# A change to a kernel

A Trainium2 kernel in raw Bass. Each change is traced through the code before it is run; then its result is given, and at the end why.

## The inputs

From the reference program:

~~~python
kernel_name = 'mk_prb_d1_jaxref_r8_91dd50'
~~~

The reference program's inputs, by name, type and shape:

~~~text
L0_attn_u: float32 [8, 512, 128]
L0_attn_W_in: float32 [128, 812]
L0_attn_W_out: float32 [256, 128]
L0_attn_dt_bias: float32 [4]
L0_attn_B_bias: float32 [4, 128]
L0_attn_C_bias: float32 [4, 128]
L0_attn_B_norm_w: float32 [128]
L0_attn_C_norm_w: float32 [128]
L0_attn_D: float32 [4]
L0_ffn_w_router: float32 [8, 128]
L0_ffn_w_up: float32 [8, 512, 128]
L0_ffn_b_up: float32 [8, 512]
L0_ffn_w_down: float32 [8, 128, 512]
L0_ffn_b_down: float32 [8, 128]
~~~

## The kernel

This version passes the check below. Parts that the changes do not touch are left out, as marked.

~~~python
import math
from contextlib import ExitStack
import concourse.bass as bass
from concourse import mybir
ALU = mybir.AluOpType
ACT = mybir.ActivationFunctionType
AX_X = mybir.AxisListType.X
F32 = mybir.dt.float32
F16 = mybir.dt.float16
I32 = mybir.dt.int32
P = 128
B, L, DM = 8, 512, 128
T = B * L // P
TB = L // P
NH, HD = 4, 64
DI = NH * HD
NA = 32
NE = 8
U = 512
UC = U // P
RB = 2 * P
XB = 2 * B * L // RB + NE
XBPAD = XB + 4
XT, XPAD = XB * RB // P, XBPAD * RB // P
BP1 = 4
EPS = 1e-5
A_FLOOR = 1e-4
C_B, C_C, C_UB, C_UC, C_DT, C_A, C_TRAP, C_ANG, C_RT = 0, 128, 256, 260, 264, 268, 272, 276, 308
NP1 = C_RT + NE
NP2 = 2 * DI
TWO_PI_HI = 6.28125
TWO_PI_LO = 2 * math.pi - TWO_PI_HI
NEVER = -1e30
R_DIFF, R_CHOSEN, R_ALL = 12, 13, 35
ROUND = 1.5 * 2.0 ** 23
def build(nc, x, w_in, cols, rows, w_out, w_up, b_up, w_dn, b_dn, out):
    xv = x.rearrange("(b t p) d -> b p t d", t=TB, p=P)
# ... lines 38 to 41 left out
    with ExitStack() as ctx:
# ... lines 43 to 46 left out
        bank = [ctx.enter_context(nc.psum_tensor(f"bank{n}", [P, 512], F32)) for n in range(8)]
        ident = sb("ident", [P, P])
        upper = sb("upper", [P, P])
        ones = sb("ones", [P, P])
# ... lines 51 to 53 left out
        before = sb("before", [P, P])
# ... lines 55 to 74 left out
        nw = rowp[:, 0:2 * P]
# ... lines 76 to 80 left out
        x_all = sb("x_all", [P, T * P])
        xh = sb("xh", [P, (T + 1) * P], F16)
        xl = sb("xl", [P, (T + 1) * P], F16)
        proj = sb("proj", [P, (T + 1) * NP1 + 2 * P])
        cs = sb("cs", [P, (T + 1) * 2 * P])
# ... lines 86 to 89 left out
        bc0 = sb("bc0", [P, T])
        r_bc = sb("r_bc", [P, 2, T + 2])
        r_t = sb("r_t", [P, 2, T + 2])
        TH = T * NH
        dt_all, adt, beta, omega, gg = (sb(n, [P, TH + NH]) for n in ("dt_all", "adt", "beta", "omega", "gg"))
# ... lines 95 to 102 left out
        sidx = sb("sidx", [P, 2, 4], I32)
        junk = sb("junk", [P, 2, P])
        bcn = sb("bcn", [P, 2 * P])
        kq = sb("kq", [P, 2, 2 * NH * P])
        rp = sb("rp", [P, 4, 2 * NH * NA])
# ... lines 108 to 114 stand in the diff
        mm = sb("mm", [P, NH * P])
        zt = sb("zt", [P, DI])
        xs_raw = sb("xs_raw", [P, 2, DI])
        sz = sb("sz", [P, 2, DI])
        xg = sb("xg", [P, 2, DI])
        xw = sb("xw", [P, 2, DI])
# ... lines 121 to 134 stand in the diff
        turned = bank[7][:, 0:RB].bitcast(F16)
        hf = sb("hf", [P, 2, 2 * RB])
        hh = sb("hh", [P, 2, 2, UC, RB], F16)
        yb = kq[:, 1, :].rearrange("p (b n) -> p b n", n=P)
        gb = [hf[:, q, :].rearrange("p (t k n) -> p t k n", t=2, k=2) for q in range(2)]
        hh32 = hh[:, :, :, :, :].rearrange("p a b c n -> p (a b c n)").bitcast(F32)
        stage = [hf[:, :, :].rearrange("p a n -> p (a n)"), hh32[:, 0:1024], hh32[:, 1024:2048], rp[:, :, :].rearrange("p a n -> p (a n)"), kq[:, 1, :]]
        NST = len(stage)
        y1, y2, y3, yg = (sb(n, [P, DI]) for n in ("y1", "y2", "y3", "yg"))
        ygt = sb("ygt", [P, DI])
        S = {n: sem(n) for n in (
# ... lines 146 to 161 stand in the diff
        el_in = [sem(f"el_in{n}") for n in range(TB)]
        block = ctx.enter_context(nc.Block())
        def tok(ap, n):
            return ap.unsqueeze(2).to_broadcast([P, NH, n])
# ... lines 166 to 174 left out
        def _(sp):
            sp.dma_start(wf[:, 0:2 * P], w_in[:, 0:2 * P]).then_inc(S["wf_in"], 16)
            sp.dma_start(wf[:, C_DT:], w_in[:, 2 * P:]).then_inc(S["wf_in"], 16)
            for b in range(B):
                sp.dma_start(x_all[:, b * 512:(b + 1) * 512].rearrange("p (t d) -> p t d", t=TB), xv[b]).then_inc(S["x_in"], 16)
            sp.wait_ge(S["zeros"], 1)
            sp.dma_start(xg_dram.rearrange("(c p r) d -> p c (r d)", p=P, r=4), zeros.unsqueeze(1).to_broadcast([P, XPAD // 4, 8 * P])
                         ).then_inc(S["xg_zeroed"], 16)
            sp.wait_ge(S["pads"], 1)
            sp.dma_start(ell_dram[TH:TH + TB * NH, :], zero4[:, :]).then_inc(S["pad_out"], 16)
            sp.wait_ge(S["ellt_sb"], 1)
            sp.dma_start(ell_dram[0:TH, :], ellt[:, :]).then_inc(S["ell_out"], 16)
            sp.wait_ge(S["ell_out"], 16)
            sp.wait_ge(S["pad_out"], 16)
            ell_t = ell_dram.rearrange("(t h) p -> t (h p)", h=NH)
            for j in range(TB):
                sp.dma_start(el[:, j, :], ell_t[j, :].partition_broadcast(P)).then_inc(el_in[j], 16)
            def prefetch(first, last):
                with sp.Fori(first, last) as i:
                    for j in range(TB):
                        sp.wait_ge(S["e_masked"], i * TB + (j + 1))
                        sp.dma_start(el[:, j, :], ell_t[bass.ds(i * TB + (TB + j), 1), :].rearrange("o n -> (o n)").partition_broadcast(P)
                                     ).then_inc(el_in[j], 16)
            def load_piece(n):
                src = w_up if n < TB else w_dn
                sp.dma_start(stage[n % NST], src[:, (n % TB) * 1024:(n % TB + 1) * 1024]).then_inc(w_raw[n % NST], 16)
            for n in range(3):
                load_piece(n)
            prefetch(0, BP1)
            for n in range(3, 2 * TB):
                if n < NST:
                    sp.wait_ge(S["intra_mm"], BP1 * TB + 1)
                    sp.wait_ge(S["kq_ready"], BP1 * TB + 1)
                else:
                    sp.wait_ge(S["wx_lo"], n - NST + 1)
# ... lines 210 to 212 left out
            sp.wait_ge(S["sent"], BP1 * TB + 2)
            sp.wait_ge(S["wx_lo"], 2 * TB)
            for g in range(2):
                sp.dma_start(xgb[:, 4 * g:4 * g + 4, :], xgv[g]).then_inc(S[f"xg_in{g}"], 16)
            with sp.Fori(0, XT // 8) as i:
                for g in range(2):
                    sp.wait_ge(S["x_t"], i * 4 + (2 * g + 2))
                    sp.dma_start(xgb[:, 4 * g:4 * g + 4, :], xgv[bass.ds(i * 2 + (2 + g), 1)].rearrange("o p t d -> (o p) t d")).then_inc(S[f"xg_in{g}"], 16)
# ... lines 221 to 235 stand in the diff
                             ao_view[:, bass.ds(i * TB, TB), 0:P]).then_inc(S["stored"], 16)
            sp.wait_ge(S["stored"], 16 * B)
        @block.gpsimd
        def _(pool):
            pl = nc.gpsimd
            for name in ("xc_made", "y_out0", "y_out1"):
                pool.sem_inc(S[name], 1)
            for name in ("gelu", "y_copied", "rows_low", "y_a"):
                pool.sem_inc(S[name], 1)
            pool.sem_inc(S["down_mm"], 2)
            pool.sem_inc(S["combine2"], 3)
            pool.sem_inc(S["sent"], 2)
            pl.memset(ident[:, :], 0.0).then_inc(S["const_zero"], 1)
            pl.memset(upper[:, :], 1.0).then_inc(S["const_zero"], 1)
            pl.memset(shift[:, :], 0.0).then_inc(S["const_zero"], 1)
            pl.memset(wrap[:, :], 0.0).then_inc(S["const_zero"], 1)
            pl.memset(ones[:, :], 1.0).then_inc(S["const_zero"], 1)
            pool.wait_ge(S["const_zero"], 5)
            pl.affine_select(out=ident[:, :], in_=ident[:, :], compare_op=ALU.not_equal, fill=1.0, base=0,
# ... lines 255 to 261 left out
            pl.memset(zeros, 0.0).then_inc(S["zeros"], 1)
            pl.affine_select(out=before[:, :], in_=ones[:, :], compare_op=ALU.is_gt, fill=0.0, base=0,
                             pattern=[[1, P]], channel_multiplier=-1).then_inc(S["const_made"], 1)
            pl.iota(tile_row[:, :], pattern=[[1, XBPAD]], base=0, channel_multiplier=0, allow_small_or_imprecise_dtypes=True).then_inc(S["iotas"], 1)
            pl.iota(full_row[:, :], pattern=[[RB, T]], base=0, channel_multiplier=0, allow_small_or_imprecise_dtypes=True).then_inc(S["iotas"], 1)
            pl.iota(first_row[:, :], pattern=[[-1, NE]], base=NE, channel_multiplier=0, allow_small_or_imprecise_dtypes=True).then_inc(S["iotas"], 1)
            pool.wait_ge(S["const_made"], 5)
            pl.tensor_copy(ident16[:, :], ident[:, :]).then_inc(S["ident_low"], 1)
            pl.memset(sel[:, :], 0.0).then_inc(S["bd_made"], 1)
            pl.memset(bds[:, :], 0.0).then_inc(S["bd_made"], 1)
            pool.wait_ge(S["bd_made"], 2)
            for p in (0, 32):
                pl.memset(sel[p:p + 1, :], 1.0).then_inc(S["bd_made"], 1)
                pool.dma_start(bds[p:p + 1, :], b_dn.rearrange("(o n) -> o n", o=1)).then_inc(S["bd_in"], 16)
            pool.wait_ge(S["bd_made"], 4)
            pl.memset(zero4[:, :], 0.0).then_inc(S["pads"], 1)
            pl.memset(xh[:, T * P:], 0.0).then_inc(S["pads"], 1)
            pl.memset(xl[:, T * P:], 0.0).then_inc(S["pads"], 1)
            pl.memset(proj[:, T * NP1:], 0.0).then_inc(S["pads"], 1)
            pl.memset(cs[:, T * 2 * P:], 0.0).then_inc(S["pads"], 1)
            pl.memset(ss[:, :, T:], 0.0).then_inc(S["pads"], 1)
# ... lines 283 to 289 stand in the diff
            def recurrence(first, last, moves):
                with pool.Fori(first, last) as i:
                    for j in range(TB):
                        n = i * TB + j
                        if j in (1, 2):
                            pool.wait_ge(S["st_made"], i * 3 + j + 1)
                            pl.tensor_tensor(heads(std[:, :]), heads(st[:, (j - 1) % 2, :]), tok(cd[:, bass.ds(i * (TB * NH) + j * NH, NH)], HD), ALU.mult
                                             ).then_inc(S["st_decayed"], 1)
                        pool.wait_ge(S["e_exp"], n + 1)
                        pool.wait_ge(el_in[(j + 1) % TB], (i + (1 if j < TB - 1 else 2)) * 16)
                        pool.wait_ge(S["x_copied"], i * TB + (j + 1) + 1)
                        pl.tensor_tensor(heads(xc[:, j % 2, :]), heads(xs_raw[:, j % 2, :]), tok(coef[:, bass.ds(i * (TB * NH) + j * NH, NH)], HD), ALU.mult
                                         ).then_inc(S["xc_made"], 1)
# ... lines 303 to 308 stand in the diff
                    pool.sem_inc(S["sent"], 1)
                if j:
                    arrived(j - 1)
                pool.wait_ge(S["staged"], 2 * (i * TB + (j + 1)))
                pl.tensor_tensor(sx[:, j % 2, :, 1, :], junk[:, :, :], sx[:, j % 2, :, 0, :], ALU.subtract).then_inc(S["rows_low"], 1)
                pool.wait_ge(S["rows_low"], i * TB + (j + 2))
                pool.sem_inc(S["go"], 1)
# ... lines 316 to 321 left out
            def fetch_results(par, n):
                pool.wait_ge(S["idx_made"], n + 1)
                pool.wait_ge(S["combine2"], 2 * n + 1)
                pool.sem_inc(S["go"], 1)
                for t in range(2):
                    for k in range(2):
                        pool.indirect_dma_start(gb[par][:, t, k, :], None, yg_dram,
# ... lines 329 to 334 stand in the diff
                pool.wait_ge(S[f"y_out{g}"], 16 * (XT // 8) + 1)
            pool.wait_ge(S["h_lo"], 2 * (XB + 2))
            fetch_results(0, 0)
# ... lines 338 to 352 stand in the diff
            act.dma_start(bu[:, :], b_up).then_inc(S["bu_in"], 16)
            act.wait_ge(S["cross_mm"], 1)
            sc.copy(wf[:, C_UB:C_DT], bank[0][:, 0:2 * NH]).then_inc(S["cross_copied"], 1)
            sc.copy(kappa[:, :], bank[1][:, 0:NH]).then_inc(S["cross_copied"], 1)
            act.wait_ge(S["ln_chain"], 6)
            sc.activation(ln_t[:, :], ve[:, :], ACT.Sqrt).then_inc(S["ln_sqrt"], 1)
            def high(i, j):
                act.wait_ge(S["xn_t"], i * TB + (j + 1))
                sc.copy(xh[:, bass.ds(i * 512 + j * P, P)], bank[j % 2][:, 0:P]).then_inc(S["xh_made"], 1)
            def project_out(i, j):
                act.wait_ge(S["proj_mm"], i * TB + (j + 1))
                ps = bank[2 + j % 2]
                sc.copy(proj[:, bass.ds(i * (TB * NP1) + j * NP1, NP1)], ps[:, 0:NP1]).then_inc(S["proj_out"], 1)
                act.wait_ge(S["sq_done"], 2 * (i * TB + j) + 1)
                for c in range(2):
                    sc.activation(junk[:, c, :], ps[:, c * P:(c + 1) * P], ACT.Square,
                                  accum_out=ss[:, c, bass.ds(i * TB + j, 1)]).then_inc(S["sq_done"], 1)
            with act.Fori(0, B) as i:
# ... lines 371 to 376 left out
            sc.activation(r_t[:, :, :], ss[:, :, :], ACT.Sqrt).then_inc(S["small_act"], 1)
            act.wait_ge(S["small"], 4)
            sc.activation(e8[:, :, :], q8[:, :, :], ACT.Exp).then_inc(S["small_act"], 1)
            pr = proj[:, 0:T * NP1].rearrange("p (t n) -> p t n", t=T)
            trap = pr[:, :, C_TRAP:C_TRAP + NH]
            sc.activation(beta[:, 0:TH].rearrange("p (t h) -> p t h", h=NH), trap, ACT.Exp, scale=-1.0).then_inc(S["small_act"], 1)
            sc.activation(omega[:, 0:TH].rearrange("p (t h) -> p t h", h=NH), trap, ACT.Exp).then_inc(S["small_act"], 1)
            act.wait_ge(S["ell_mm"], 1)
            sc.copy(ell[:, 0:TH], bank[5][:, 0:TH]).then_inc(S["small_act"], 1)
            sc.activation(expell[:, 0:TH], bank[5][:, 0:TH], ACT.Exp).then_inc(S["small_act"], 1)
            sc.mul(nell[:, 0:TH], bank[5][:, 0:TH], -1.0).then_inc(S["small_act"], 1)
            sc.activation(cd[:, 0:TH], bank[6][:, 0:TH], ACT.Exp).then_inc(S["small_act"], 1)
            act.wait_ge(S["ellt_mm"], 1)
            sc.copy(ellt[:, :], bank[7][:, 0:P]).then_inc(S["ellt_sb"], 1)
            act.wait_ge(S["small"], 25)
            sc.activation(dece[:, :], dece[:, :], ACT.Exp).then_inc(S["small_act"], 1)
# ... lines 393 to 407 stand in the diff
                e.then_inc(S["e_exp"], 1)
            def norms(at, rb, rc):
                sc.activation(bcn[:, 0:P], proj[:, at(C_B)], ACT.Copy, scale=rb)
                sc.activation(bcn[:, P:], proj[:, at(C_C)], ACT.Copy, scale=rc).then_inc(S["b_norm"], 1)
            def zx_out(par, n):
                act.wait_ge(S["zx_mm"], n + 1)
                ps = bank[0]
                sc.activation(zt[:, :], ps[:, 0:DI], ACT.Tanh, scale=0.5).then_inc(S["z_tanh"], 1)
                sc.copy(xs_raw[:, par, :], ps[:, DI:2 * DI]).then_inc(S["x_copied"], 1)
            def kq_out(n):
                act.wait_ge(S["kq_tr"], n + 1)
                sc.copy(kqt[:, 0, :], bank[2][:, :]).then_inc(S["kt_copied"], 1)
                sc.copy(kqt[:, 1, :], bank[3][:, :]).then_inc(S["qt_copied"], 1)
            act.wait_ge(S["small"], 40)
            norms(lambda c: slice(c, c + P), r_bc[:, 0, 0:1], r_bc[:, 1, 0:1])
            act.wait_ge(S["e_masked"], 1)
# ... lines 424 to 429 left out
            def recurrence(first, last, moves):
              with act.Fori(first, last) as i:
                for j in range(TB):
                    t, nxt = i * TB + j, i * TB + (j + 1)
                    if j:
                        act.wait_ge(S["inter_mm"], i * 3 + j)
                        act.wait_ge(S["y_b"], t + 1)
# ... lines 437 to 441 left out
                    act.wait_ge(S["sz_made"], nxt + 1)
                    act.wait_ge(S["xg_made"], t + 1)
                    act.wait_ge(S["xw_made"], t + 1)
# ... lines 445 to 457 left out
            def stage_rows(i, j):
                act.wait_ge(S["sent"], i * TB + (j + 1))
                act.wait_ge(S["rows_low"], i * TB + (j + 1))
                for t in range(2):
                    n = i * 8 + (2 * j + t)
                    sc.activation(junk[:, t, :], x_all[:, bass.ds(n * P, P)], ACT.Identity,
                                  bias=nmr[:, bass.ds(n, 1)], scale=rstd[:, bass.ds(n, 1)]).then_inc(S["rows_made"], 1)
# ... lines 465 to 470 left out
            def stage_places(i, j):
                i = i - BP1
                act.wait_ge(gath[j % 2], i * 128 + (64 * (j // 2) + 64))
                for t in range(2):
                    n = i * 8 + (2 * j + t)
                    sc.activation(x_all[:, bass.ds(n * P, P)], gb[j % 2][:, t, 0, :], ACT.Copy, scale=gate[:, 0, bass.ds(n, 1)]).then_inc(S["combine1"], 1)
                places((j + 1) % 2, i * TB + (j + 1), bass.ds(i * 16 + (j + 1) * 4, 4))
            recurrence(0, BP1, stage_rows)
            act.wait_ge(S["sent"], BP1 * TB + 2)
            for n in range(2 * TB):
                act.wait_ge(w_raw[n % NST], 16 * (n // NST + 1))
                sc.copy(piece(n, 0), by_chunk(stage[n % NST])).then_inc(S["wx_hi"], 1)
            def copy_rows(par, n):
                act.wait_ge(S["x_t"], n + 1)
                sc.copy(xgt[:, par, :, :], turned.rearrange("p (q n) -> p q n", q=2)).then_inc(S["xg_copied"], 1)
            def gelus(par, n, b):
                for half in range(2):
# ... lines 488 to 490 left out
                    for c in range(UC // 2):
                        g = sc.activation(hf[:, half, c * RB:(c + 1) * RB], up_banks[par][half][:, c * RB:(c + 1) * RB], ACT.Gelu,
                                          bias=bu[:, 2 * half + c:][:, bass.ds(b, 1)])
# ... lines 494 to 502 left out
            with act.Fori(0, XB // 8) as i:
                for k in range(8):
                    copy_rows((k + 1) % 2, i * 8 + (k + 3))
                    at = bias_at(bass.ds(i * 8 + (k + 2), 1))
                    act.wait_ge(S["down_mm"], i * 8 + (k + 3))
                    sc.copy(y1[:, :].rearrange("p (t n) -> p t n", t=2), bank[1][:, :].rearrange("p (t q n) -> p t q n", t=2, q=2)[:, :, 1, :]).then_inc(S["y_lo"], 1)
                    gelus(k % 2, i * 8 + (k + 2), at)
            places(0, 0, slice(0, 4))
            recurrence(BP1, B, stage_places)
# ... lines 512 to 519 stand in the diff
            v.tensor_tensor(cross[:, 2 * NH:], bb_t, cb_t, ALU.mult).then_inc(S["cross_made"], 1)
            dve.wait_ge(S["wf_in"], 32)
            dve.wait_ge(S["cross_copied"], 1)
            v.tensor_copy(wh[:, :], wf[:, :]).then_inc(S["w_hi"], 1)
            dve.wait_ge(S["w_hi"], 1)
            v.tensor_tensor(wl[:, :], wf[:, :], wh[:, :], ALU.subtract).then_inc(S["w_lo"], 1)
            dve.wait_ge(S["rows_in"], 16)
# ... lines 527 to 530 left out
            dve.wait_ge(S["x_in"], 16 * B)
            with dve.Fori(0, B) as i:
                for j in range(TB):
                    v.bn_stats(stats[:, bass.ds(i * 24 + j * 6, 6)], x_all[:, bass.ds(i * 512 + j * P, P)]).then_inc(S["stats_done"], 1)
# ... lines 535 to 538 left out
            v.tensor_tensor(nmr[:, :], me, mo, ALU.subtract).then_inc(S["ln_chain"], 1)
# ... lines 540 to 558 left out
            dve.wait_ge(S["ln_chain"], 12)
            def normalise(i, j):
                v.tensor_scalar(xn[:, j, :], x_all[:, bass.ds(i * 512 + j * P, P)], rstd[:, bass.ds(i * TB + j, 1)], nmr[:, bass.ds(i * TB + j, 1)],
                                ALU.mult, ALU.add).then_inc(S["xn_made"], 1)
            def low(i, j):
# ... lines 564 to 591 stand in the diff
                count[0] += 1
                return count[0]
            def after(n):
                dve.wait_ge(S["small"], n)
            dve.wait_ge(S["pads"], 15)
            dve.wait_ge(S["b8"], 2)
            dve.wait_ge(S["sq_done"], 2 * T + 1)
            pr = proj[:, 0:T * NP1].rearrange("p (t n) -> p t n", t=T)
            n = step(v.tensor_scalar(ss[:, :, :], ss[:, :, :], 1.0 / P, EPS, ALU.mult, ALU.add))
            n = step(v.tensor_tensor(v8[:, :, :], pr[:, :, C_DT:C_DT + 2 * NH], bias8[:, :].unsqueeze(1).to_broadcast([P, T, 2 * NH]), ALU.add))
# ... lines 602 to 714 left out
            rstep(v.tensor_tensor(tmp.rearrange("p t e -> p (t e)").rearrange("p (e t) -> p e t", e=NE), ut[:, :, T - 1:T].to_broadcast([P, NE, T]),
                                  full_row[:, :].unsqueeze(1).to_broadcast([P, NE, T]), ALU.is_gt))
            rstep(v.tensor_reduce(rt_tiles[:, :], tmp.rearrange("p t e -> p (t e)").rearrange("p (e t) -> p e t", e=NE), AX_X, ALU.add))
            rstep(v.tensor_tensor_scan(rt_end[:, :], ones[:, 0:NE], rt_tiles[:, :], 0.0, ALU.mult, ALU.add))
            rstep(v.tensor_tensor(rt_start[:, :], rt_end[:, :], rt_tiles[:, :], ALU.subtract))
            te_ = rp[:, :, :].rearrange("p a n -> p (a n)")[:, 0:XBPAD * NE].rearrange("p (s e) -> p s e", e=NE)
            rstep(v.tensor_tensor(te_, tile_row[:, :].unsqueeze(2).to_broadcast([P, XBPAD, NE]), rt_end[:, :].unsqueeze(1).to_broadcast([P, XBPAD, NE]), ALU.is_ge))
            ts_ = rp[:, :, :].rearrange("p a n -> p (a n)")[:, XBPAD * NE:XBPAD * (NE + 1)]
            rstep(v.tensor_reduce(ts_, te_, AX_X, ALU.add))
            rstep(v.tensor_scalar(tile_expert[:, :], ts_, NE - 1.0, float(U), ALU.min, ALU.mult))
            rstep(v.tensor_scalar(tile_bias[:, :], ts_, NE - 1.0, float(UC), ALU.min, ALU.mult))
            rstep(v.tensor_tensor(cnt[:, :], upto[:, :], cnt[:, :], ALU.subtract))
            rstep(v.scalar_tensor_tensor(out=et, in0=rt_start[:, :].unsqueeze(2).to_broadcast([P, NE, T]), scalar=float(RB), in1=et, op0=ALU.mult, op1=ALU.add))
            rstep(v.tensor_tensor(lg2, bank[2][:, 0:T * NE].rearrange("p (t e) -> p t e", e=NE), cnt[:, :].rearrange("p (e t) -> p t e", e=NE), ALU.add))
            for k, oh in enumerate((oh1, oh2)):
# ... lines 730 to 757 stand in the diff
                k4 = kq[:, par, :].rearrange("p (q h n) -> p q h n", q=2, h=NH)
                b4 = kq_bias.rearrange("p (q h n) -> p q h n", q=2, h=NH)
                for q in range(2):
                    s = v.tensor_tensor(k4[:, q], bcn[:, q * P:(q + 1) * P].unsqueeze(1).to_broadcast([P, NH, P]), b4[:, q], ALU.add)
                    s.then_inc(S["kq_biased"], 1)
                dve.wait_ge(S["kq_biased"], 2 * n + 2)
                x1, x2 = k4[:, :, :, 0:NA], k4[:, :, :, NA:2 * NA]
                r = [rp[:, k, :].rearrange("p (q h n) -> p q h n", q=2, h=NH) for k in range(4)]
                c, s = (cv[:, k, :].rearrange("p (h n) -> p h n", h=NH).unsqueeze(1).to_broadcast([P, 2, NH, NA]) for k in range(2))
# ... lines 767 to 771 left out
                v.tensor_tensor(x1, r[0], r[1], ALU.subtract).then_inc(S["kq_first"], 1)
                v.tensor_tensor(x2, r[2], r[3], ALU.add).then_inc(S["kq_ready"], 1)
            dve.wait_ge(S["cos_made"], B + 1)
            rope(slice(0, 2 * P), 0, 0)
            def recurrence(first, last, extra):
              with dve.Fori(first, last) as i:
                for j in range(TB):
# ... lines 779 to 782 left out
                    dve.wait_ge(S["x_copied"], nxt + 1)
                    v.scalar_tensor_tensor(out=sz[:, par, :], in0=zt[:, :], scalar=1.0, in1=bank[0][:, 0:DI], op0=ALU.add, op1=ALU.mult).then_inc(S["sz_made"], 1)
                    xr = heads(xs_raw[:, par, :])
                    v.tensor_tensor(heads(xg[:, par, :]), xr, tok(gg[:, hs], HD), ALU.mult).then_inc(S["xg_made"], 1)
                    v.tensor_tensor(heads(xw[:, par, :]), xr, tok(ge[:, hs], HD), ALU.mult).then_inc(S["xw_made"], 1)
                    dve.wait_ge(S["w_mm"], i * 3 + min(j, 3) + 1)
                    rope(bass.ds((i * (TB * 2 * P) + (j + 1) * 2 * P), 2 * P), 1 - par, nxt)
                    dve.wait_ge(S["s_mm"], nxt)
                    dve.wait_ge(S["e_exp"], nxt + 1)
                    dve.wait_ge(S["intra_mm"], t + 1)
                    v.tensor_tensor(mm[:, :], bank[4][:, :], em[:, par, :], ALU.mult).then_inc(S["m_made"], 1)
                    if j < 3:
                        dve.wait_ge(S["w_mm"], i * 3 + (j + 1) + 1)
                        if j == 0:
                            v.tensor_copy(st[:, 0, :], bank[6][:, 0:DI]).then_inc(S["st_made"], 1)
                        else:
                            dve.wait_ge(S["st_decayed"], i * 2 + j)
                            v.tensor_tensor(st[:, j % 2, :], std[:, :], bank[6][:, 0:DI], ALU.add).then_inc(S["st_made"], 1)
# ... lines 801 to 803 left out
                        v.tensor_tensor(y2[:, :], bank[5][:, 0:DI], xc[:, par, :], ALU.add).then_inc(S["y_b"], 1)
# ... lines 805 to 808 left out
                        v.tensor_tensor(y2[:, :], y1[:, :], y3[:, :], ALU.add).then_inc(S["y_b"], 1)
# ... lines 810 to 813 left out
            def combine(i, j):
                i = i - BP1
                dve.wait_ge(gath[j % 2], i * 128 + (64 * (j // 2) + 64))
                for t in range(2):
                    at = bass.ds(i * (8 * P) + (2 * j + t) * P, P)
                    dve.wait_ge(S["combine1"], i * 8 + (2 * j + t + 1))
                    v.scalar_tensor_tensor(out=x_all[:, at], in0=gb[j % 2][:, t, 1, :], scalar=gate[:, 1, bass.ds(i * 8 + (2 * j + t), 1)], in1=x_all[:, at],
                                           op0=ALU.mult, op1=ALU.add).then_inc(S["combine2"], 1)
            recurrence(0, BP1, lambda i, j: None)
            dve.wait_ge(S["bd_in"], 32)
            dve.wait_ge(S["intra_mm"], BP1 * TB + 1)
            dve.wait_ge(S["sent"], BP1 * TB + 2)
# ... lines 826 to 829 left out
            v.tensor_tensor(bd[32:33, :], bds[32:33, :], bd[32:33, :], ALU.subtract).then_inc(S["bd_made"], 1)
            for n in range(2 * TB):
                dve.wait_ge(S["wx_hi"], n + 1)
                v.tensor_tensor(piece(n, 1), by_chunk(stage[n % NST]), piece(n, 0), ALU.subtract).then_inc(S["wx_lo"], 1)
            def split_hidden(par, n):
                if not isinstance(n, int):
                    dve.wait_ge(S["down_mm"], n + 1)
                for half in range(2):
# ... lines 838 to 842 left out
                    v.tensor_tensor(l, f, h, ALU.subtract).then_inc(S["h_lo"], 1)
            def results(k, n):
                dve.wait_ge(S["y_lo"], n + 1)
                v.tensor_tensor(yb[:, 2 * k:2 * k + 2, :], y1[:, :].rearrange("p (t n) -> p t n", t=2),
                                bank[1][:, :].rearrange("p (t q n) -> p t q n", t=2, q=2)[:, :, 0, :], ALU.add).then_inc(S["y_copied"], 1)
            split_hidden(0, 0)
            split_hidden(1, 1)
            with dve.Fori(0, XB // 8) as i:
                for k in range(8):
                    if k % 2 == 0:
                        dve.wait_ge(S[f"y_out{k // 2 % 2}"], i * 32 + (k // 4) * 16 + 1)
                    results(k % 4, i * 8 + k)
                    split_hidden(k % 2, i * 8 + (k + 2))
# ... lines 856 to 871 stand in the diff
            te.matmul(bank[0][:, NH:2 * NH], wct, cross[:, NH:2 * NH], start=True, stop=True)
            te.matmul(bank[1][:, 0:NH], ones[:, :], cross[:, 2 * NH:], start=True, stop=True).then_inc(S["cross_mm"], 1)
            pe.wait_ge(S["w_lo"], 1)
            pe.wait_ge(S["cross_copied"], 2)
            def three(ps, at, cols):
                te.matmul(ps, xh[:, at], wh[:, cols], start=True, stop=False)
                te.matmul(ps, xh[:, at], wl[:, cols], start=False, stop=False)
                return te.matmul(ps, xl[:, at], wh[:, cols], start=False, stop=True)
            def turn(i, j):
                pe.wait_ge(S["xn_made"], i * TB + (j + 1))
                if j >= 2:
                    pe.wait_ge(S["xl_made"], i * TB + (j - 1) + 1)
                else:
                    pe.wait_ge(S["xl_made"], i * TB + 1)
                te.transpose(bank[j % 2][:, 0:P], xn[:, j, :], ident[:, :]).then_inc(S["xn_t"], 1)
            def project(i, j):
                pe.wait_ge(S["xl_made"], i * TB + (j + 1) + 1)
                pe.wait_ge(S["sq_done"], 2 * (i * TB + max(j - 1, 0)) + 1)
                three(bank[2 + j % 2][:, 0:NP1], bass.ds(i * 512 + j * P, P), slice(0, NP1)).then_inc(S["proj_mm"], 1)
            with pe.Fori(0, B) as i:
# ... lines 892 to 897 left out
            te.matmul(bank[5][:, 0:TH], upper[:, :], adt[:, 0:TH], start=True, stop=True)
            te.matmul(bank[6][:, 0:TH], ones[:, :], adt[:, 0:TH], start=True, stop=True).then_inc(S["ell_mm"], 1)
            te.matmul(bank[4][:, 0:TH], shift[:, :], omega[:, 0:TH], start=True, stop=False)
            te.matmul(bank[4][:, 0:TH], wrap[:, :], omega[:, NH:TH + NH], start=False, stop=True).then_inc(S["ell_mm"], 1)
            pe.wait_ge(S["small_act"], 5)
            te.transpose(bank[7][:, 0:P], ell[:, 0:TH], ident[:, :]).then_inc(S["ellt_mm"], 1)
            pe.wait_ge(S["route"], R_CHOSEN)
# ... lines 905 to 917 stand in the diff
                pe.wait_ge(S["kq_ready"], n + 1)
                pe.wait_ge(S["kq_first"], n + 1)
                pe.wait_ge(S["qt_copied"], n)
                for q in range(2):
                    for h in range(NH):
                        m = te.transpose(bank[2 + q][:, h * P:(h + 1) * P], kq[:, par, (q * NH + h) * P:(q * NH + h + 1) * P], ident[:, :])
                m.then_inc(S["kq_tr"], 1)
            def scores(n):
                pe.wait_ge(S["kt_copied"], n + 1)
                pe.wait_ge(S["qt_copied"], n + 1)
                pe.wait_ge(S["m_made"], n + 1)
# ... lines 929 to 935 stand in the diff
            scores(0)
            def recurrence(first, last):
              with pe.Fori(first, last) as i:
                for j in range(TB):
                    par = j % 2
                    t, nxt = i * TB + j, i * TB + (j + 1)
                    pe.wait_ge(S["st_made"], i * 3 + j + 1)
                    if j:
                        pe.wait_ge(S["y_a"], i * 3 + j)
                        for h in range(NH):
                            c = slice(h * HD, (h + 1) * HD)
                            m = te.matmul(bank[1][:, c], kqt[:, 1, h * P:(h + 1) * P], st[:, (j - 1) % 2, c], start=True, stop=True)
                        m.then_inc(S["inter_mm"], 1)
                    if j < 3:
                        pe.wait_ge(S["xw_made"], nxt + 1)
                        for h in range(NH):
                            c = slice(h * HD, (h + 1) * HD)
                            m = te.matmul(bank[6][:, c], kq[:, par, h * P:(h + 1) * P], xw[:, par, c], start=True, stop=True)
                        m.then_inc(S["w_mm"], 1)
                    pe.wait_ge(S["x_copied"], nxt + 1)
                    pe.wait_ge(S["sz_made"], nxt + 1)
                    zx(bass.ds(i * 512 + (j + 1) * P, P))
                    pe.wait_ge(S["m_made"], nxt + 1)
                    pe.wait_ge(S["xg_made"], nxt + 1)
                    pe.wait_ge(S["y_b"], t + 1)
# ... lines 961 to 963 left out
                    m.then_inc(S["intra_mm"], 1)
                    turn_kq(1 - par, nxt)
                    pe.wait_ge(S["y_gated"], nxt)
                    pe.wait_ge(S["out_copied"], t + 1)
                    for c in range(2):
                        m = te.transpose(bank[7][:, c * P:(c + 1) * P], yg[:, c * P:(c + 1) * P], ident[:, :])
                    m.then_inc(S["yt_mm"], 1)
# ... lines 971 to 977 left out
            def turn_rows(k, n, load):
# ... lines 979 to 982 left out
                for q in range(2):
                    for t in range(2):
                        at = (q * 2 + t) * P
# ... lines 986 to 1031 left out
def kernel(L0_attn_u, L0_attn_W_in, L0_attn_W_out, L0_attn_dt_bias, L0_attn_B_bias, L0_attn_C_bias,
# ... lines 1033 to 1040 left out
    bw, cw = np.asarray(L0_attn_B_norm_w), np.asarray(L0_attn_C_norm_w)
# ... lines 1042 to 1059 left out
~~~

## The check

Each version is built for the chip and then run in the instruction-level simulator with its race detector on. The run must end, and the outputs must be finite and agree with the reference within bounds. A version can fail by a data race, a semaphore race, a deadlock, NaN or inf, wrong values, a read of memory that it has not written, or a refusal by the build. The simulator fills memory that was never written with NaN and refuses most reads of bytes that still belong to an earlier tile. The race detector takes semaphore waits and drains, with what follows from them, as order. Queue order serves between TensorE's matmuls and transposes, except in the row-tile case below; on another engine it does not order a compute instruction's write after an earlier compute instruction's read, whatever the distance. It also counts as data races, when nothing orders them, two engines on one PSUM bank and 32-partition quadrant, reads included; two matmuls from different row tiles of one tiling mode into one bank and quadrant; and two Pool instructions in which different Q7 cores both read or both write the same 16 partitions, the cores being counted from each operand's start partition. A wait on an engine's compute instruction covers its earlier compute instructions. Most reads of SBUF or PSUM bytes last written under another tensor's name are refused, padding included.

## Change 1, to the kernel above

~~~diff
--- before.py
+++ after.py
@@ -108,7 +108,7 @@
         kqt = sb("kqt", [P, 2, NH * P])
         el = sb("el", [P, TB, NH * P])
         ee = sb("ee", [P, 2, NH * P])
-        ang, th, tk, ta = (kq[:, k // 2, (k % 2) * 512:(k % 2 + 1) * 512] for k in range(4))
+        ang, th = (tuple(kq[:, k, q * 512:(q + 1) * 512] for q in range(2)) for k in range(2))
         xn, bw = (ee[:, k, :].rearrange("p (t n) -> p t n", t=TB) for k in range(2))
         v8, e8, s8, q8 = (el[:, k, 0:T * 2 * NH].rearrange("p (t n) -> p t n", t=T) for k in range(4))
         p8 = el[:, 0, 256:512].rearrange("p (t n) -> p t n", t=T)
@@ -121,14 +121,15 @@
         xc = sb("xc", [P, 2, DI])
         st = sb("st", [P, 2, DI])
         std = sb("std", [P, DI])
+        tk, ta = (a[:, :, :].rearrange("p a n -> p (a n)") for a in (xg, xw))
         zeros = cs[:, 0:4 * P].bitcast(F16)
-        xback = [a.rearrange("p (t d) -> p t d", t=TB) for a in (kq[:, 0, 0:512], kq[:, 0, 512:1024], kq[:, 1, 0:512], kq[:, 1, 512:1024],
-                                                                 el[:, 0, :], el[:, 1, :], el[:, 2, :], el[:, 3, :])]
         x16, p16 = x_all[:, :].bitcast(F16), proj[:, :].bitcast(F16)
         NU = NE * U
         wu_h, wu_l = x16[:, 0:NU], x16[:, NU:2 * NU]
         wd = p16[:, 0:2 * NU].rearrange("p (m q n) -> p m q n", q=2, n=P)
         bd = p16[:, 2 * NU:2 * NU + NE * P]
+        x_in2 = proj[:, 0:T * P]
+        assert T * P <= BP1 * TB * NP1
         assert (2 * NU + NE * P) * 2 <= BP1 * TB * NP1 * 4 and 4 * NU <= T * P * 4
         xgb = rp[:, :, :].rearrange("p a n -> p (a n)").bitcast(F16).rearrange("p (b n) -> p b n", n=2 * P)
         xgt = sx[:, :, :, :, :].rearrange("p a q t n -> p a q (t n)")
@@ -146,16 +147,16 @@
             "x_in", "wf_in", "cols_in", "rows_in", "wo_in", "const_zero", "const_made", "pads",
             "cross_made", "kappa_in", "cross_mm", "cross_copied", "w_hi", "w_lo", "wo_half", "b8",
             "stats_done", "ln_chain", "ln_sqrt", "xn_made", "xn_t", "xh_made", "xl_made",
-            "proj_mm", "proj_out", "sq_done", "bc_weighted", "bc0_done",
+            "proj_mm", "proj_out", "sq_done", "bc_weighted", "bw_made", "bc0_done",
             "small", "small_act", "om_shift", "ell_mm", "ellt_mm", "ellt_sb", "ell_out", "pad_out",
-            "r_sqrt", "ang_made", "theta_mm", "red1", "red2", "red3", "red4", "sin_made", "abs_made", "cos_made",
+            "r_sqrt", "ang_made", "theta_mm", "red1", "red2", "red3", "red4", "red5", "sin_made", "abs_made", "cos_made",
             "zx_mm", "z_tanh", "x_copied", "sz_made", "xg_made", "xw_made", "xc_made",
             "b_norm", "kq_biased", "rotated", "kq_first", "kq_ready",
             "kq_tr", "kt_copied", "qt_copied", "s_mm", "e_exp", "e_masked", "m_made",
             "inter_mm", "w_mm", "intra_mm", "st_decayed", "st_made", "y_a", "y_b", "y_c", "y_gated",
             "yt_mm", "yt_copied", "out_mm", "out_copied", "out_sum", "stored", "iotas", "route", "rt_mask", "rt_mm", "rt_exp", "xg_zeroed", "zeros", "staged", "xg_in0", "xg_in1",
             "wx_hi", "wx_lo", "bd_in", "bd_made", "bu_in", "x_t", "xg_copied", "up_mm", "gelu", "h_hi", "h_lo",
-            "down_mm", "y_lo", "y_copied", "y_out0", "y_out1", "idx_made", "combine1", "combine2", "x_again", "moe_sum", "sent", "rows_made", "go", "rows_low", "ident_low")}
+            "down_mm", "y_lo", "y_copied", "y_out0", "y_out1", "idx_made", "combine1", "combine2", "x_again", "x_added", "sent", "rows_made", "go", "rows_low", "ident_low")}
         scat = [sem(f"scat{n}") for n in range(2)]
         gath = [sem(f"gath{n}") for n in range(2)]
         w_raw = [sem(f"w_raw{n}") for n in range(NST)]
@@ -221,15 +222,10 @@
                 for g in range(2):
                     sp.wait_ge(S["y_copied"], i * 4 + (2 * g + 2 + 1))
                     sp.dma_start(ygv[bass.ds(i * 2 + g, 1)].rearrange("o p t d -> (o p) t d"), yb[:, 4 * g:4 * g + 4, :]).then_inc(S[f"y_out{g}"], 16)
+            sp.wait_ge(S["down_mm"], XB + 2)
+            for b in range(B):
+                sp.dma_start(x_in2[:, b * 512:(b + 1) * 512].rearrange("p (t d) -> p t d", t=TB), xv[b]).then_inc(S["x_again"], 16)
             prefetch(BP1, B)
-            for b in range(B):
-                if b == 0:
-                    sp.wait_ge(S["out_copied"], T + 1)
-                    sp.wait_ge(S["s_mm"], T + 1)
-                    sp.wait_ge(S["e_masked"], T + 1)
-                    for j in range(TB):
-                        sp.wait_ge(el_in[j], 16 * (B + 1))
-                sp.dma_start(xback[b], xv[b]).then_inc(S["x_again"], 16)
             with sp.Fori(0, B) as i:
                 sp.wait_ge(S["out_sum"], i + 1)
                 sp.dma_start(ov[bass.ds(i, 1)].rearrange("o p t d -> (o p) t d"),
@@ -283,7 +279,25 @@
             pl.memset(slot[:, T:, :], 0.0).then_inc(S["pads"], 1)
             for a in (dt_all, omega, gg, expell, ge, coef, cd, nell):
                 pl.memset(a[:, TH:], 0.0).then_inc(S["pads"], 1)
+            pool.wait_ge(S["rows_in"], 16)
+            with pool.Fori(0, B) as i:
+                pv = proj[:, bass.ds(i * (TB * NP1), TB * NP1)].rearrange("p (t n) -> p t n", t=TB)
+                pool.wait_ge(S["proj_out"], i * TB + TB)
+                pl.tensor_tensor(pv[:, :, 0:2 * P], pv[:, :, 0:2 * P], nw.unsqueeze(1).to_broadcast([P, TB, 2 * P]), ALU.mult).then_inc(S["bc_weighted"], 1)
+                pool.wait_ge(S["bc_weighted"], i + 1)
+                pool.wait_ge(S["bc0_done"], i + 1)
+                pl.tensor_tensor(bw[:, :, :], pv[:, :, C_B:C_B + P], pv[:, :, C_C:C_C + P], ALU.mult).then_inc(S["bw_made"], 1)
             pool.wait_ge(S["small"], 40)
+            with pool.Fori(0, B // 2) as i:
+                for par in range(2):
+                    n = i * 2 + par
+                    pool.wait_ge(S["theta_mm"], n + 1)
+                    pv = proj[:, bass.ds(n * (TB * NP1), TB * NP1)].rearrange("p (t n) -> p t n", t=TB)
+                    for t in range(TB):
+                        a = pl.tensor_tensor(ang[par][:, t * P:(t + 1) * P].rearrange("p (h n) -> p h n", h=NH),
+                                             pv[:, t, C_ANG:C_ANG + NA].unsqueeze(1).to_broadcast([P, NH, NA]),
+                                             tok(dt_all[:, bass.ds(n * (TB * NH) + t * NH, NH)], NA), ALU.mult)
+                    a.then_inc(S["ang_made"], 1)
             pool.wait_ge(el_in[0], 16)
             pl.affine_select(out=heads(ee[:, 0, :]), in_=heads(el[:, 0, :]), compare_op=ALU.is_gt,
                              fill=NEVER, base=0, pattern=[[0, NH], [1, P]], channel_multiplier=-1).then_inc(S["e_masked"], 1)
@@ -303,6 +317,8 @@
                         pl.affine_select(out=heads(ee[:, (j + 1) % 2, :]), in_=heads(el[:, (j + 1) % TB, :]), compare_op=ALU.is_gt,
                                          fill=NEVER, base=0, pattern=[[0, NH], [1, P]], channel_multiplier=-1).then_inc(S["e_masked"], 1)
                         moves(i, j)
+                        if first == BP1 and j >= 2:
+                            add_input(i, j)
             def send(i, j):
                 def arrived(k):
                     pool.wait_ge(scat[k % 2], i * 128 + 64 * (k // 2 + 1))
@@ -329,6 +345,11 @@
                                                 bass.IndirectOffsetOnAxis(ap=sidx[:, par, 2 * t + k:2 * t + k + 1], axis=0)).then_inc(gath[par], 16)
             def fetch(i, j):
                 fetch_results((j + 1) % 2, (i - BP1) * TB + (j + 1))
+            def add_input(i, j):
+                n = (i - BP1) * TB + 2 * (j - 2)
+                pool.wait_ge(S["x_again"], 16 * B)
+                at = cs[:, bass.ds(n * (2 * P), 4 * P)].rearrange("p (t c) -> p t c", t=2)[:, :, 0:P]
+                pl.tensor_tensor(at, at, x_in2[:, bass.ds(n * P, 2 * P)].rearrange("p (t c) -> p t c", t=2), ALU.add).then_inc(S["x_added"], 1)
             pool.wait_ge(S["xg_zeroed"], 16)
             recurrence(0, BP1, send)
             for g in range(2):
@@ -338,15 +359,17 @@
             recurrence(BP1, B, fetch)
             pool.wait_ge(gath[0], 16 * 4 * (BP1 * TB // 2 + 1))
             pool.wait_ge(S["x_again"], 16 * B)
-            for b in range(B):
+            pool.wait_ge(S["out_copied"], T + 1)
+            for b in range(BP1, B):
                 at = ao_view[:, b * TB:(b + 1) * TB, 0:P]
-                pool.wait_ge(S["moe_sum"], b + 1)
-                pl.tensor_tensor(at, at, xback[b], ALU.add).then_inc(S["out_sum"], 1)
+                pl.tensor_tensor(at, at, x_in2[:, b * 512:(b + 1) * 512].rearrange("p (t d) -> p t d", t=TB), ALU.add).then_inc(S["x_added"], 1)
         @block.scalar
         def _(act):
             sc = nc.scalar
-            for name in ("sq_done", "cos_made", "sin_made", "abs_made", "e_exp", "out_copied", "x_copied"):
+            for name in ("sq_done", "cos_made", "e_exp", "out_copied", "x_copied"):
                 act.sem_inc(S[name], 1)
+            act.sem_inc(S["sin_made"], 2)
+            act.sem_inc(S["abs_made"], 2)
             act.dma_start(colp[:, :], cols).then_inc(S["cols_in"], 16)
             act.dma_start(rowp[:, :], rows.partition_broadcast(P)).then_inc(S["rows_in"], 16)
             act.dma_start(wo[:, :, :], w_out.rearrange("(c p) d -> p c d", p=P)).then_inc(S["wo_in"], 16)
@@ -393,15 +416,16 @@
             act.wait_ge(S["route"], R_DIFF)
             sc.activation(rt_m2[:, :], rt_m2[:, :], ACT.Exp).then_inc(S["rt_exp"], 1)
             act.wait_ge(S["xg_zeroed"], 16)
-            with act.Fori(0, B) as i:
-                act.wait_ge(S["red4"], i + 1 + 1)
-                cv = cs[:, bass.ds(i * (TB * 2 * P), TB * 2 * P)].rearrange("p (t c n) -> p t c n", t=TB, c=2)
-                tv = th[:, :].rearrange("p (t n) -> p t n", t=TB)
-                sc.activation(cv[:, :, 1, :], tv, ACT.Sin).then_inc(S["sin_made"], 1)
-                act.wait_ge(S["cos_made"], i + 1)
-                sc.activation(ta[:, :], th[:, :], ACT.Abs).then_inc(S["abs_made"], 1)
-                act.wait_ge(S["abs_made"], i + 1 + 1)
-                sc.activation(cv[:, :, 0, :], ta[:, :].rearrange("p (t n) -> p t n", t=TB), ACT.Sin, bias=math.pi / 2, scale=-1.0).then_inc(S["cos_made"], 1)
+            with act.Fori(0, B // 2) as i:
+                for par in range(2):
+                    n = i * 2 + par
+                    act.wait_ge(S["red5"], n + 1)
+                    cv = cs[:, bass.ds(n * (TB * 2 * P), TB * 2 * P)].rearrange("p (t c n) -> p t c n", t=TB, c=2)
+                    sc.activation(cv[:, :, 1, :], th[par].rearrange("p (t n) -> p t n", t=TB), ACT.Sin).then_inc(S["sin_made"], 1)
+                    act.wait_ge(S["cos_made"], n + 1)
+                    sc.activation(ta[:, :], th[par], ACT.Abs).then_inc(S["abs_made"], 1)
+                    act.wait_ge(S["abs_made"], n + 3)
+                    sc.activation(cv[:, :, 0, :], ta[:, :].rearrange("p (t n) -> p t n", t=TB), ACT.Sin, bias=math.pi / 2, scale=-1.0).then_inc(S["cos_made"], 1)
             def exps(par, col):
                 for h in range(NH):
                     e = sc.activation(em[:, par, h * P:(h + 1) * P], ee[:, par, h * P:(h + 1) * P], ACT.Exp, bias=nell[:, col(h)])
@@ -512,8 +536,9 @@
         @block.vector
         def _(dve):
             v = nc.vector
-            for name in ("bc0_done", "red4", "m_made", "y_b", "st_made", "sz_made", "xg_made", "xw_made", "xl_made"):
+            for name in ("bc0_done", "m_made", "y_b", "st_made", "sz_made", "xg_made", "xw_made", "xl_made"):
                 dve.sem_inc(S[name], 1)
+            dve.sem_inc(S["red3"], 2)
             dve.wait_ge(S["cols_in"], 16)
             v.tensor_scalar(cross[:, 0:NH], cb_t, wn_b, None, ALU.mult).then_inc(S["cross_made"], 1)
             v.tensor_scalar(cross[:, NH:2 * NH], bb_t, wn_c, None, ALU.mult).then_inc(S["cross_made"], 1)
@@ -564,28 +589,23 @@
                 dve.wait_ge(S["xh_made"], i * TB + (j + 1))
                 at = bass.ds(i * 512 + j * P, P)
                 v.tensor_tensor(xl[:, at], bank[j % 2][:, 0:P], xh[:, at], ALU.subtract).then_inc(S["xl_made"], 1)
-            def weigh(i):
-                dve.wait_ge(S["proj_out"], i * TB + TB)
-                pv = proj[:, bass.ds(i * (TB * NP1), TB * NP1)].rearrange("p (t n) -> p t n", t=TB)
-                v.tensor_tensor(pv[:, :, 0:2 * P], pv[:, :, 0:2 * P], nw.unsqueeze(1).to_broadcast([P, TB, 2 * P]), ALU.mult).then_inc(S["bc_weighted"], 1)
-                dve.wait_ge(S["bc_weighted"], i + 1)
-                dve.wait_ge(S["bc0_done"], i * TB + 1)
+            def products(i):
+                dve.wait_ge(S["bw_made"], i + 1)
+                v.tensor_reduce(bc0[:, bass.ds(i * TB, TB)], bw[:, :, :], AX_X, ALU.add).then_inc(S["bc0_done"], 1)
+            def sequence(i):
                 for j in range(TB):
-                    at = i * (TB * NP1) + j * NP1
-                    v.scalar_tensor_tensor(out=bw[:, j, :], in0=proj[:, bass.ds(at + C_B, P)], scalar=1.0, in1=proj[:, bass.ds(at + C_C, P)],
-                                           op0=ALU.mult, op1=ALU.mult, accum_out=bc0[:, bass.ds(i * TB + j, 1)]).then_inc(S["bc0_done"], 1)
+                    low(i, j)
+                    if not isinstance(i, int) or i == 0 or j < TB - 2:
+                        normalise(i + (j + 2) // TB, (j + 2) % TB)
+                    if j == 1 and not (isinstance(i, int) and i == 0):
+                        products(i - 1)
             normalise(0, 0)
             normalise(0, 1)
-            with dve.Fori(0, B - 1) as i:
-                for j in range(TB):
-                    low(i, j)
-                    normalise(i + (j + 2) // TB, (j + 2) % TB)
-                weigh(i)
-            for j in range(TB):
-                low(B - 1, j)
-                if j < TB - 2:
-                    normalise(B - 1, j + 2)
-            weigh(B - 1)
+            sequence(0)
+            with dve.Fori(1, B - 1) as i:
+                sequence(i)
+            sequence(B - 1)
+            products(B - 1)
             count = [0]
             def step(ins):
                 ins.then_inc(S["small"], 1)
@@ -730,28 +750,21 @@
                 rstep(v.tensor_tensor(tmp, oh, lg2, ALU.mult))
                 rstep(v.tensor_reduce(slot[:, 0:T, k], tmp, AX_X, ALU.add))
             assert rcount[0] == R_ALL, rcount
-            def angle_steps(i, par):
-                pv = proj[:, bass.ds(i * (TB * NP1), TB * NP1)].rearrange("p (t n) -> p t n", t=TB)
-                for t in range(TB):
-                    a = v.tensor_tensor(ang[:, t * P:(t + 1) * P].rearrange("p (h n) -> p h n", h=NH),
-                                        pv[:, t, C_ANG:C_ANG + NA].unsqueeze(1).to_broadcast([P, NH, NA]),
-                                        tok(dt_all[:, bass.ds(i * (TB * NH) + t * NH, NH)], NA), ALU.mult)
-                a.then_inc(S["ang_made"], 1)
-            with dve.Fori(0, B) as i:
-                dve.wait_ge(S["theta_mm"], i + 1)
-                angle_steps(i, 0)
-                dve.wait_ge(S["theta_mm"], i + 1 + 1)
-                v.tensor_scalar(tk[:, :], bank[0][:, :], 1.0 / (2 * math.pi), ROUND, ALU.mult, ALU.add).then_inc(S["red1"], 1)
-                dve.wait_ge(S["red1"], i + 1)
-                v.tensor_scalar(tk[:, :], tk[:, :], ROUND, None, ALU.subtract).then_inc(S["red2"], 1)
-                dve.wait_ge(S["red2"], i + 1)
-                dve.wait_ge(S["sin_made"], i + 1)
-                dve.wait_ge(S["abs_made"], i + 1)
-                v.scalar_tensor_tensor(out=th[:, :], in0=tk[:, :], scalar=-TWO_PI_HI, in1=bank[0][:, :], op0=ALU.mult, op1=ALU.add).then_inc(S["red3"], 1)
-                dve.wait_ge(S["red3"], 2 * i + 1)
-                v.scalar_tensor_tensor(out=th[:, :], in0=tk[:, :], scalar=-TWO_PI_LO, in1=th[:, :], op0=ALU.mult, op1=ALU.add).then_inc(S["red3"], 1)
-                dve.wait_ge(S["red3"], 2 * i + 2)
-                v.tensor_scalar(th[:, :], th[:, :], math.pi, -math.pi, ALU.min, ALU.max).then_inc(S["red4"], 1)
+            with dve.Fori(0, B // 2) as i:
+                for par in range(2):
+                    n = i * 2 + par
+                    dve.wait_ge(S["theta_mm"], n + 3)
+                    v.tensor_scalar(tk[:, :], bank[par][:, :], 1.0 / (2 * math.pi), ROUND, ALU.mult, ALU.add).then_inc(S["red1"], 1)
+                    dve.wait_ge(S["red1"], n + 1)
+                    v.tensor_scalar(tk[:, :], tk[:, :], ROUND, None, ALU.subtract).then_inc(S["red2"], 1)
+                    dve.wait_ge(S["red2"], n + 1)
+                    dve.wait_ge(S["sin_made"], n + 1)
+                    dve.wait_ge(S["abs_made"], n + 1)
+                    v.scalar_tensor_tensor(out=th[par], in0=tk[:, :], scalar=-TWO_PI_HI, in1=bank[par][:, :], op0=ALU.mult, op1=ALU.add).then_inc(S["red3"], 1)
+                    dve.wait_ge(S["red3"], n + 3)
+                    v.scalar_tensor_tensor(out=th[par], in0=tk[:, :], scalar=-TWO_PI_LO, in1=th[par], op0=ALU.mult, op1=ALU.add).then_inc(S["red4"], 1)
+                    dve.wait_ge(S["red4"], n + 1)
+                    v.tensor_scalar(th[par], th[par], math.pi, -math.pi, ALU.min, ALU.max).then_inc(S["red5"], 1)
             def rope(ct, par, n):
                 cv = cs[:, ct].rearrange("p (c n) -> p c n", c=2)
                 dve.wait_ge(S["b_norm"], n + 1)
@@ -856,16 +869,17 @@
             for g in range(2):
                 dve.wait_ge(S[f"y_out{g}"], 16 * (XT // 8) + 1)
             recurrence(BP1, B, combine)
+            dve.wait_ge(S["combine2"], T + 3)
             for b in range(B):
                 at = ao_view[:, b * TB:(b + 1) * TB, 0:P]
-                dve.wait_ge(S["out_copied"], T + 1)
-                dve.wait_ge(S["combine2"], T + 3)
-                v.tensor_tensor(at, at, x_all[:, b * 512:(b + 1) * 512].rearrange("p (t n) -> p t n", t=TB), ALU.add).then_inc(S["moe_sum"], 1)
+                dve.wait_ge(S["x_added"], 2 * (B - BP1) + max(b - BP1 + 1, 0))
+                v.tensor_tensor(at, at, x_all[:, b * 512:(b + 1) * 512].rearrange("p (t n) -> p t n", t=TB), ALU.add).then_inc(S["out_sum"], 1)
         @block.tensor
         def _(pe):
             te = nc.tensor
-            for name in ("theta_mm", "intra_mm", "w_mm", "yt_mm"):
+            for name in ("intra_mm", "w_mm", "yt_mm"):
                 pe.sem_inc(S[name], 1)
+            pe.sem_inc(S["theta_mm"], 2)
             pe.wait_ge(S["cross_made"], 3)
             pe.wait_ge(S["const_made"], 5)
             te.matmul(bank[0][:, 0:NH], wbt, cross[:, 0:NH], start=True, stop=True)
@@ -905,13 +919,15 @@
             pe.wait_ge(S["const_made"], 5)
             te.matmul(bank[2][:, 0:T * NE], before[:, :], mm[:, 0:T * NE], start=True, stop=True).then_inc(S["rt_mm"], 1)
             te.matmul(bank[3][:, 0:T * NE], ones[:, :], mm[:, 0:T * NE], start=True, stop=True).then_inc(S["rt_mm"], 1)
-            with pe.Fori(0, B) as i:
-                pe.wait_ge(S["ang_made"], i + 1)
-                pe.wait_ge(S["red4"], i + 1)
-                te.matmul(bank[0][:, :], upper[:, :], ang[:, :], start=True, stop=False)
-                for k in range(1, TB):
-                    m = te.matmul(bank[0][:, k * P:], ones[:, :], ang[:, 0:(TB - k) * P], start=False, stop=(k == TB - 1))
-                m.then_inc(S["theta_mm"], 1)
+            with pe.Fori(0, B // 2) as i:
+                for par in range(2):
+                    n = i * 2 + par
+                    pe.wait_ge(S["ang_made"], n + 1)
+                    pe.wait_ge(S["red3"], n + 1)
+                    te.matmul(bank[par][:, :], upper[:, :], ang[par], start=True, stop=False)
+                    for k in range(1, TB):
+                        m = te.matmul(bank[par][:, k * P:], ones[:, :], ang[par][:, 0:(TB - k) * P], start=False, stop=(k == TB - 1))
+                    m.then_inc(S["theta_mm"], 1)
             def zx(at):
                 three(bank[0][:, :], at, slice(NP1, NP1 + NP2)).then_inc(S["zx_mm"], 1)
             def turn_kq(par, n):
@@ -929,7 +945,7 @@
                 for h in range(NH):
                     m = te.matmul(bank[4][:, h * P:(h + 1) * P], kqt[:, 0, h * P:(h + 1) * P], kqt[:, 1, h * P:(h + 1) * P], start=True, stop=True)
                 m.then_inc(S["s_mm"], 1)
-            pe.wait_ge(S["red4"], B + 1)
+            pe.wait_ge(S["red5"], B)
             pe.wait_ge(S["proj_out"], T)
             zx(slice(0, P))
             turn_kq(0, 0)
~~~

### Trace

1. The hunks in order.
 - `ang` and `th` become pairs in `kq`.
 - `tk` and `ta` move to `xg` and `xw`; `xback` goes; `x_in2` aliases `proj`.
 - The semaphores `bw_made`, `red5` and `x_added` come in; `moe_sum` goes.
 - SP reloads x into `x_in2` before `prefetch(BP1, B)`.
 - Pool takes over the weighting, the product into `bw`, and the angles.
 - Pool gains `add_input` in the second recurrence, and its tail handles only b = 4..7.
 - ACT's sine loop is unrolled by two, with `sin_made` and `abs_made` starting at 2.
 - DVE gets `products` and `sequence`; the reduction uses two buffers, and `red3` starts at 2.
 - DVE does the final sum into `out_sum`.
 - PE's theta loop alternates `bank[0]` and `bank[1]`, with `theta_mm` starting at 2.

2. Shapes. T = 32, TB = 4, NP1 = 316. `xg` is [P, 2, 256], so `tk` is [P, 512], as is `ta`. `x_in2` is 4096 fp32 columns against 16*316 = 5056, so the assert holds. No allocation grows except three semaphores in place of one.

3. Weighting on Pool. Block i waits `proj_out` >= 4i+4, multiplies `pv[:, :, 0:256]` by `nw` after `rows_in` 16, waits `bc_weighted` i+1, then waits `bc0_done` i+1. All operands are SBUF fp32, legal for Pool, and all start at partition 0, so each Q7 core keeps to its own rows. The read after the in-place write has its wait, which the Trainium skill's GPSIMD page asks for where cores differ.

4. Can `bw` be overwritten before `tensor_reduce` has read it? `bc0_done` starts at 1. Block 0 passes at 1. Block 3 needs 4, which is 1 plus `products(0)` to `products(2)`. Block 7 needs 8, through `products(6)`. DVE waits `bw_made` i+1 before reading. `bw` is `ee[:, 1, :]`, apart from `xn` in `ee[:, 0, :]`. Both directions are ordered.

5. Does `sequence` lose or repeat a tile? `sequence(0)` runs low(0,0..3) and normalises (0,2), (0,3), (1,0), (1,1). The loop covers i = 1..6 the same way. `sequence(7)` normalises only (7,2) and (7,3). Products: loop trip 1 makes product 0, trip 6 makes 5, `sequence(7)` makes 6, and the last line makes 7. All are present once.

6. Deadlock between DVE and Pool? At block i, j = 1, DVE waits `bw_made` >= i, which needs block i-1 projected. The old `weigh(i-1)` demanded the same `proj_out` earlier, with fewer normalised tiles given to PE, so PE and ACT can reach it. Pool's own need there is `bc0_done` >= i, made one block before. No cycle. Pool's `pads` and `iotas` work precedes the new loop.

7. Readers of the new results. ACT's `norms` reads weighted B and C after `small` 40; DVE's small chain follows `bw_made` 8, which covers every `bc_weighted`. The reads of `bc0` and any other wait on `bc0_done` would lie in lines left out; the count is now 9 instead of 33, and nothing printed waits for 33.

8. Angles. Pool waits `small` 40 (for `dt_all`), then `theta_mm` >= n+1 before writing `ang[par]`. With the start at 2, n = 0 and 1 pass; n = 2 needs 3, meaning the matmul of n = 0; n = 7 needs 8, meaning n = 5. That is the last reader of the same buffer. Whether the routing temporaries lie in `kq` while Pool now starts earlier is decided in lines left out; the printed ones lie in `rp` and `mm`.

9. PSUM. PE waits `red3` >= n+1 before `bank[par]`. `red3` starts at 2, so n = 2 needs 3: the HI step of n = 0, the final reader of that bank. At n = 7 it needs 8, the step of n = 5. DVE reads at `theta_mm` >= n+3, its own n-th group. PE writing one bank while DVE reads the other is on different banks, so no collision. The first matmul of each group covers 512 columns with start=True, and the shorter ones accumulate on bits it has set, as the Trainium skill's PSUM page describes.

10. DVE chain. `tk` RAW: `red1` n+1 and `red2` n+1. `th[par]` WAR against ACT: `sin_made` and `abs_made` >= n+1; from 2, n = 2 needs 3, the reads of n = 0. Then `red3` n+3 and `red4` n+1 stand before the next step each. Is `tk` rewritten while the LO step reads it? The `red4` wait before the clamp covers that read. All closed.

11. ACT chain. `red5` n+1 is the clamp of n. `ta` is rewritten after `cos_made` n+1, meaning the cosine of n-1, and read after `abs_made` n+3. DVE waits `cos_made` 9 before `rope` writes `kq` and before `xg`/`xw` are written. The last cosine implies `red5` 8 and `theta_mm` 10, so readers of `ang`, `th` and `ta` are finished. PE waits `red5` 8 before reusing bank 0 and, later, bank 1.

12. Reload of x. Does the DMA overwrite live weights? `wd` fills fp32 columns 0..4095, and `bd` starts at 4096. SP waits `down_mm` XB+2 = 42; the start is 2 and there are 40 blocks, and ACT's last wait is 32+7+3 = 42 as well, so 42 is the true final count. Tiles 16 and up of `proj` start at column 5056, untouched. SP only then enters `prefetch`; it needs `e_masked` from the later recurrence, so nothing there was needed sooner. `x_again` is waited only at its full 128, so shared counting is harmless.

13. `add_input`. i = 4, j = 2 gives n = 0; i = 4, j = 3 gives 2; i = 7, j = 3 gives 14. That covers tiles 0..15 once, 8 increments. Could ACT still be writing those outputs? At t = 18 Pool has waited `x_copied` >= 20, and ACT has long left tiles 0 and 1; for tiles 14 and 15, t = 31 requires 33. An ACT wait covers its earlier copies. The `rope` reads of these tiles precede ACT's overwriting. The function is defined before the call of `recurrence`, so the name resolves.

14. Tail. Pool waits `out_copied` 33 for b = 4..7 and raises `x_added` to 9..12. DVE waits 8 for b = 0..3, then 9, 10, 11, 12. Addresses agree if `ao_view` is the 256-column tiling of `cs`; its definition is left out, though `cs` in `add_input` uses 256 per tile. `combine2` 35 is 3+32. SP stores on `out_sum` i+1 from DVE alone.

15. Weighing. No printed place fails. The riskiest new access is the x DMA into `proj` over the down weights, closed by `sp.wait_ge(S["down_mm"], XB + 2)`; next come the double-buffered angle banks, closed by `red3` n+1. What stays open is only in lines left out (routing temporaries, a possible `bc0_done` wait). The forecast is a pass.

Verdict before the run: it passes the check (chance of passing: 82 in 100).

### Result

The version passed the check.

## Why change 1 passed

A near version failed with a semaphore race:

~~~text
SemaphoreRace: Pool (I-6273) waits for semaphore $211 x_again >= 16, which can be met by SP (I-190) (incremented it to 16) and also by SP (I-197) (incremented it to 128): on hardware the wait may pass after either.
~~~

From that version to this one:

~~~diff
--- before.py
+++ after.py
@@ -318,5 +318,5 @@
                                          fill=NEVER, base=0, pattern=[[0, NH], [1, P]], channel_multiplier=-1).then_inc(S["e_masked"], 1)
                         moves(i, j)
-                        if first == BP1:
+                        if first == BP1 and j >= 2:
                             add_input(i, j)
             def send(i, j):
@@ -347,8 +347,8 @@
                 fetch_results((j + 1) % 2, (i - BP1) * TB + (j + 1))
             def add_input(i, j):
-                n = (i - BP1) * TB + j
-                pool.wait_ge(S["x_again"], (i - BP1) * 16 + 16)
-                at = cs[:, bass.ds(n * (2 * P), P)]
-                pl.tensor_tensor(at, at, x_in2[:, bass.ds(n * P, P)], ALU.add).then_inc(S["x_added"], 1)
+                n = (i - BP1) * TB + 2 * (j - 2)
+                pool.wait_ge(S["x_again"], 16 * B)
+                at = cs[:, bass.ds(n * (2 * P), 4 * P)].rearrange("p (t c) -> p t c", t=2)[:, :, 0:P]
+                pl.tensor_tensor(at, at, x_in2[:, bass.ds(n * P, 2 * P)].rearrange("p (t c) -> p t c", t=2), ALU.add).then_inc(S["x_added"], 1)
             pool.wait_ge(S["xg_zeroed"], 16)
             recurrence(0, BP1, send)
@@ -873,5 +873,5 @@
             for b in range(B):
                 at = ao_view[:, b * TB:(b + 1) * TB, 0:P]
-                dve.wait_ge(S["x_added"], BP1 * TB + max(b - BP1 + 1, 0))
+                dve.wait_ge(S["x_added"], 2 * (B - BP1) + max(b - BP1 + 1, 0))
                 v.tensor_tensor(at, at, x_all[:, b * 512:(b + 1) * 512].rearrange("p (t n) -> p t n", t=TB), ALU.add).then_inc(S["out_sum"], 1)
         @block.tensor
~~~

The place where this could most easily break is the reload of x. SP issues eight DMAs into `x_in2` back to back, each adding 16 to the one semaphore `x_again`, with no wait between them.

The near version waited `(i - BP1) * 16 + 16`, which is 16 on the first trip. The message says that this wait can be met by SP I-190 or by I-197, which brings the count to 128. A value of 16 therefore does not show that the first block has landed. The Trainium skill's DMA page gives the same rule: the engines finish independently, and completions of a later DMA can fill the count of an earlier one.

The passing version waits `pool.wait_ge(S["x_again"], 16 * B)`, that is 128, which only all eight DMAs together can reach. The adds are postponed to j = 2 and 3 and take two tiles each. They run 8 times, and DVE's `2 * (B - BP1)` is 8 too.

The reload also lies over the down weights in `proj`. `sp.wait_ge(S["down_mm"], XB + 2)`, 42, holds it until the matmuls are done. The angle buffers are paired, and `theta_mm`, `red3`, `sin_made` and `abs_made`, each started at 2, admit a rewrite only after block n-2 has been read.

The trace in hindsight. The forecast was right. Step 12 decided it: "`x_again` is waited only at its full 128" is exactly what separates this version from the near one. Steps 13 and 14 matched the 8 early adds to DVE's waits of 8 and then 9 to 12. One reason in step 12 is loose: the first wait of `prefetch(BP1, B)` is `e_masked` >= 17, which the first recurrence already reaches (1 + 16), so only the later loads need the second recurrence. The conclusion holds, because Pool first waits for that load at t = 19. Step 7 on readers of `bc0`, step 8 on routing temporaries in `kq`, and step 14 on `ao_view` rested on lines left out. The pass settles these for the checker; no run on a chip is shown. Step 12's total of 42 for `down_mm` also leans on increments that are not printed.

To carry over. When a reload is split into several DMAs that share one semaphore without waits between them, check that every consumer waits for the full total, and that the number of adds still equals the count its reader waits for.
